# A change to a kernel

A Trainium2 kernel in Tile for eight cores. Each change is traced through the code before it is run; then its result is given, and at the end why.

## The reference

~~~python
import numpy as np
import jax
import jax.numpy as jnp
def _softmax(x, axis=-1):
    return jax.nn.softmax(x, axis=axis)
def _gelu(x):
    return jax.nn.gelu(x, approximate=True)
def _silu(x):
    return jax.nn.silu(x)
def _sigmoid(x):
    return jax.nn.sigmoid(x)
def _layernorm(x, axis=-1, eps=1e-05):
    m = jnp.mean(x, axis=axis, keepdims=True)
    v = jnp.var(x, axis=axis, keepdims=True)
    return (x - m) / jnp.sqrt(v + eps)
def _scatter_add(tgt, idx, src, axis=0):
    return tgt.at[idx].add(src)
def _segment_sum(src, seg, n):
    return jax.ops.segment_sum(src, seg, n)
kernel_name = 'mk_adj_preln_d2_adj_r2_2010b6'
def setup_float32(seed: int=0):
    np.random.seed(seed)
    _w = jnp.asarray
    def _rec_inputs():
        import jax
        import jax.numpy as jnp
        _gk = jax.random.key(0)
        x = -0.000929 + 1 * jax.random.normal(jax.random.fold_in(_gk, 1), (8192, 64), jnp.float32)
        _a = jax.random.bernoulli(jax.random.fold_in(_gk, 2), 0.000244141, (8192, 8192))
        _a = jnp.logical_or(_a, jnp.swapaxes(_a, -1, -2))
        _a = jnp.logical_or(_a, jnp.eye(8192, dtype=bool))
        _af = _a.astype(jnp.float32)
        _af = _af * jax.random.uniform(jax.random.fold_in(_gk, 3), (8192, 8192), jnp.float32, 0.05, 1)
        adj = _af
        return (x, adj)
    x, adj = _rec_inputs()
    def _L0_gnn_setup():
        import jax, jax.numpy as jnp
        import numpy as np
        P_DROP = 0.1
        key = jax.random.key(0)
        k1, k2, k3 = jax.random.split(key, 3)
        N, D = (8192, 64)
        x = jax.random.normal(k1, (N, D), dtype=jnp.float32)
        adj = jax.random.uniform(k2, (N, N), dtype=jnp.float32)
        u = jax.random.uniform(k3, (N, D), dtype=jnp.float32)
        return {'x': x, 'adj': adj, 'u': u}
    _L0_gnn_all = _L0_gnn_setup()
    _L0_gnn_in = {k: v for k, v in _L0_gnn_all.items() if k in ('u',)}
    del _L0_gnn_all
    def _L1_gnn_setup():
        import jax, jax.numpy as jnp
        import numpy as np
        N = 8192
        F_IN = 64
        F_OUT = 64
        key = jax.random.key(0)
        k1, k2, k3 = jax.random.split(key, 3)
        inp = jax.random.normal(k1, (N, F_IN), dtype=jnp.float32)
        adj = jax.random.uniform(k2, (N, N), dtype=jnp.float32)
        limit = np.sqrt(6.0 / (F_IN + F_OUT)).astype(np.float32)
        W = jax.random.uniform(k3, (F_IN, F_OUT), dtype=jnp.float32, minval=-limit, maxval=limit)
        b = jnp.zeros((F_OUT,), dtype=jnp.float32)
        return {'input': inp, 'adj': adj, 'W': W, 'b': b}
    _L1_gnn_all = _L1_gnn_setup()
    _L1_gnn_in = {k: v for k, v in _L1_gnn_all.items() if k in ('W', 'b')}
    del _L1_gnn_all
    return {'x': x, 'adj': adj, 'L0_gnn_u': _L0_gnn_in['u'], 'L1_gnn_W': _L1_gnn_in['W'], 'L1_gnn_b': _L1_gnn_in['b']}
def reference_float32(x, adj, L0_gnn_u, L1_gnn_W, L1_gnn_b):
    import jax
    import jax.numpy as jnp
    def _L0_gnn_ref(x, adj, u):
        import jax, jax.numpy as jnp
        import numpy as np
        P_DROP = 0.1
        keep = (u >= P_DROP).astype(x.dtype)
        x_drop = x * keep / (1.0 - P_DROP)
        return jnp.matmul(adj, x_drop)
    def _L1_gnn_ref(input, adj, W, b):
        import jax, jax.numpy as jnp
        import numpy as np
        N = 8192
        F_IN = 64
        F_OUT = 64
        h = input @ W
        out = adj @ h + b
        return out
    h = jnp.maximum(_layernorm(x, axis=-1), 0.0)
    x = x + _L0_gnn_ref(h, adj, L0_gnn_u)
    h = jnp.maximum(_layernorm(x, axis=-1), 0.0)
    x = x + _L1_gnn_ref(h, adj, L1_gnn_W, L1_gnn_b)
    return x
_drawn_inputs = setup_float32
def setup_float32(seed=0):
    import zlib
    import numpy as np
    out = dict(_drawn_inputs(seed))
    spreads = {'L1_gnn_b': (0.0, 0.1)}
    factors = {}
    for name, (base, spread) in spreads.items():
        noise = np.random.default_rng([zlib.crc32(name.encode()), seed]).standard_normal(out[name].shape)
        drawn = base * np.exp(spread * noise) if base else spread * noise
        out[name] = jnp.asarray(drawn.astype(out[name].dtype))
    for name, factor in factors.items():
        out[name] = (out[name] * factor).astype(out[name].dtype)
    return out
def setup_inputs():
    return {k: jnp.asarray(v).astype(jnp.bfloat16) for k, v in setup_float32(0).items()}
def reference(**inputs):
    out = reference_float32(**{k: v.astype(jnp.float32) for k, v in inputs.items()})
    return jax.tree.map(lambda v: v.astype(jnp.bfloat16), out)
~~~

## The kernel

This version passes the check below.

~~~python
from concourse import mybir
F32 = mybir.dt.float32
BF16 = mybir.dt.bfloat16
ALU = mybir.AluOpType
AX = mybir.AxisListType
ACTF = mybir.ActivationFunctionType
ALL = [list(range(8))]
def input_shard_spec():
    return {}
LAST = ((0, 3), (3, 2), (5, 2), (7, 1))
def plan():
    MM, HALF, FLIP = 34, 3200, 602
    flips, t, free = {}, 2500, 8300
    for c in range(8):
        t += 2900 if c == 1 else 364 if c > 1 else 0
        for R0, n in ((0, 4), (4, 4)) if c < 7 else LAST:
            t += HALF * n // 4
            free = max(free + (900 if R0 == 0 and 0 < c < 7 else 0), t + 1000)
            for R in range(R0, R0 + n):
                free += FLIP
                flips[c, R] = free
    last = t
    cuts = lambda c: ((0, 4), (4, 2), (6, 1), (7, 1)) if c < 7 else ((0, 3), (3, 2), (5, 1), (6, 1), (7, 1))
    ready = {("l1", c, R0, n): max(13200, flips[c, R0 + n - 1] + 180) for c in range(8) for R0, n in cuts(c)}
    cost = lambda op: {"l1": op[-1] * 8 * MM, "l2": 4 * MM}.get(op[0], 120)
    rank = lambda op: (0,) if op[0] in ("turn", "project") else (1, op[1], op[2]) if op[0] == "l1" else (2, op[2], op[1], op[3]) if op[2] < 6 else (2, 6 + op[1] // 4, op[2], op[1])
    now, order = 0, []
    while ready:
        able = [op for op in ready if ready[op] <= now]
        if not able:
            now = min(ready.values())
            continue
        op = min(able, key=rank)
        del ready[op]
        order.append(op)
        now += cost(op)
        if op[0] == "l1" and op[2] + op[3] == 8:
            ready["turn", op[1]] = now + (900 if op[1] != 6 else 1250)
        elif op[0] == "turn":
            ready["project", op[1]] = now + 330
        elif op[0] == "project":
            j = op[1]
            sent = now + 700
            seen = sent + 1100 + (min(3600, last - sent) if sent < last else 0)
            for i in range(8):
                for h in range(2):
                    ready["l2", i, j, h] = max(seen, flips[i, 4 * h + 3] + 180)
    return order
def kernel(tc, ins, outs):
    import concourse.bass as bass
    from concourse.masks import make_identity
    nc = tc.nc
    x, adj, u = ins["x"], ins["adj"], ins["L0_gnn_u"]
    W, b = ins["L1_gnn_W"], ins["L1_gnn_b"]
    out = outs[0]
    D = 64
    with (
        tc.sbuf_pool(name="const", bufs=1) as const,
        tc.sbuf_pool(name="nat", bufs=3) as natp,
        tc.sbuf_pool(name="tail", bufs=1) as tailp,
        tc.sbuf_pool(name="work", bufs=2) as work,
        tc.sbuf_pool(name="once", bufs=1) as once,
        tc.psum_pool(name="pl", bufs=2) as pl,
        tc.psum_pool(name="pa", bufs=1) as pap,
    ):
        xs = const.tile([128, 8, D], BF16, name="xs")
        us = const.tile([128, 8, D], BF16, name="us")
        ws = const.tile([D, D], BF16, name="ws")
        bs = const.tile([128, D], BF16, name="bs")
        identb = const.tile([128, 128], BF16, name="identb")
        adjT = [const.tile([128, 8, 4, 256], BF16, name=f"adjT{c}") for c in range(8)]
        h1m = const.tile([128, 8 * D], BF16, name="h1m")
        h1a = const.tile([128, 8, 8 * D], BF16, name="h1a")
        g2m = [const.tile([128, D], BF16, name=f"g2m{c}") for c in range(8)]
        g2a = [const.tile([128, 8, D], BF16, name=f"g2a{c}") for c in range(8)]
        om = [const.tile([128, 2 * D], BF16, name=f"om{g}") for g in range(4)]
        oa = [const.tile([128, 8, 4 * D], BF16, name=f"oa{g}") for g in range(2)]
        x1 = const.tile([128, 8, D], F32, name="x1")
        mhalf = const.tile([128, 1], F32, name="mhalf")
        eps = const.tile([128, 1], F32, name="eps")
        acc2 = [pap.tile([128, 2, D], F32, name=f"acc2{g}") for g in range(4)]
        with tc.collective(
            replica_groups=ALL, shared_outs=[h1a[:]] + [g[:] for g in g2a] + [o[:] for o in oa], sems=11
        ) as cc:
            sems = list(cc.sems)
            def send(dst, src, k):
                cc.remote_dma_broadcast_einops(dst[:], src[:], remote_sem=sems[k], repeat="R p f -> S p R f")
            pid = nc.partition_id()
            nc.gpsimd.memset(eps[:], 1e-5)
            nc.gpsimd.memset(mhalf[:], -0.5)
            make_identity(nc, identb[:])
            def alloc(c, h):
                if c < 7:
                    return [(4 * h, 4, natp.tile([128, 4, 1024], BF16, name="nat"))]
                return [(R, n, tailp.tile([128, 4, 256 * n], BF16, name=f"tail{R}")) for R, n in (LAST[:2], LAST[2:])[h]]
            rows = adj[:, :].rearrange("(s R i c) (a j) -> c a R i s j", s=4, R=8, i=32, c=8, a=4)
            def load(c, tiles, order=(0, 2, 1, 3)):
                for R, n, nat in tiles:
                    for a in order:
                        lo = 256 * R
                        nc.sync.dma_start(out=nat[32 * a:32 * a + 32], in_=rows[c, a, bass.ds(pid, 1), :, :, lo:lo + 256 * n].rearrange("R i s j -> (R i) s j"))
            def flip(c, tiles):
                tf = adjT[c][:].rearrange("p R t i -> p (R t i)").bitcast(F32).rearrange("p (R t s i) -> p R t s i", R=8, t=4, s=4)
                for R0, n, nat in tiles:
                    natf = nat[:].bitcast(F32).rearrange("p s (R j t) -> p R t s j", R=n, t=4)
                    for R in range(n):
                        nc.vector.transpose(out=tf[:, R0 + R], in_=natf[:, R])
            def l1(c, acc, R0, n):
                for R in range(R0, R0 + n):
                    for cj in range(8):
                        t, r = cj // 2, cj % 2
                        lhsT = adjT[c][:, R, t, :].rearrange("p (i r) -> p r i", r=2)[:, r, :]
                        nc.tensor.matmul(acc[:], lhsT, h1a[:, R, cj * D:cj * D + D], start=False, stop=(R == 7 and cj == 7))
            started = [False] * 4
            def l2(i, j, h):
                t, r = j // 2, j % 2
                for R in range(4 * h, 4 * h + 4):
                    lhsT = adjT[i][:, R, t, :].rearrange("p (i r) -> p r i", r=2)[:, r, :]
                    nc.tensor.matmul(acc2[i // 2][:, i % 2, :], lhsT, g2a[j][:, R, :], start=not started[i // 2], stop=(j == 7 and R == 7), skip_group_check=True)
                    started[i // 2] = True
            def h1():
                st = work.tile([128, 8, 6], F32, name="st8")
                mv = work.tile([128, 8, 2], F32, name="mv8")
                rs = work.tile([128, 8], F32, name="rs8")
                xc = once.tile([128, 8, D], F32, name="xc")
                keep = once.tile([128, 8, D], BF16, name="keep")
                nc.gpsimd.tensor_scalar(out=keep[:], in0=us[:], scalar1=0.1, scalar2=None, op0=ALU.is_ge)
                for c in range(8):
                    nc.vector.bn_stats(out=st[:, c, :], in_=xs[:, c, :])
                for c in range(8):
                    nc.vector.bn_aggr(out=mv[:, c, :], in_=st[:, c, :])
                nc.scalar.activation(rs[:], mv[:, :, 1], ACTF.Sqrt, bias=eps[:])
                nc.vector.tensor_tensor(out=xc[:], in0=xs[:], in1=mv[:, :, 0:1].to_broadcast([128, 8, D]), op=ALU.subtract)
                nc.vector.scalar_tensor_tensor(out=xc[:], in0=xc[:], scalar=0.0, in1=keep[:], op0=ALU.max, op1=ALU.mult)
                nc.vector.tensor_scalar_mul(rs[:], rs[:], 0.9)
                nc.vector.reciprocal(rs[:], rs[:])
                nc.vector.tensor_tensor(out=h1m[:].rearrange("p (c d) -> p c d", d=D), in0=xc[:], in1=rs[:].unsqueeze(2).to_broadcast([128, 8, D]), op=ALU.mult)
                return h1m
            def send_h1():
                send(h1a, h1m, 0)
                cc.wait_inc(sems[0], 16, acquire=[h1a[:]])
            def ln(c, acc):
                hc = work.tile([128, D], BF16, name="hc")
                rs = work.tile([128, 1], F32, name="rs")
                if c == 6:
                    sm = work.tile([128, 1], F32, name="sm")
                    sq = work.tile([128, D], F32, name="sq")
                    v = work.tile([128, 1], F32, name="v")
                    nc.scalar.activation(x1[:, c, :], acc[:], ACTF.Copy, accum_out=sm[:])
                    nc.gpsimd.tensor_scalar(out=sm[:], in0=sm[:], scalar1=-1.0 / D, scalar2=None, op0=ALU.mult)
                    nc.scalar.activation(hc[:], acc[:], ACTF.Relu, bias=sm[:])
                    nc.scalar.activation(sq[:], acc[:], ACTF.Square, bias=sm[:], accum_out=v[:])
                    nc.gpsimd.tensor_scalar(out=v[:], in0=v[:], scalar1=1.0 / D, scalar2=1e-5, op0=ALU.mult, op1=ALU.add)
                    nc.gpsimd.tensor_tensor(out=rs[:], in0=v[:], in1=mhalf[:], op=ALU.pow)
                    return hc, rs
                nm = work.tile([128, 1], F32, name="nm")
                sc = work.tile([128, D], F32, name="sc")
                st = work.tile([128, 6], F32, name="st")
                mv = work.tile([128, 2], F32, name="mv")
                nc.vector.tensor_scalar(out=sc[:], in0=acc[:], scalar1=-1.0 / D, scalar2=None, op0=ALU.mult, op1=ALU.add, accum_out=nm[:])
                nc.vector.tensor_scalar(out=hc[:], in0=acc[:], scalar1=nm[:], scalar2=0.0, op0=ALU.add, op1=ALU.max)
                nc.vector.bn_stats(out=st[:], in_=acc[:])
                nc.vector.bn_aggr(out=mv[:], in_=st[:])
                nc.vector.tensor_scalar(out=rs[:], in0=mv[:, 1:2], scalar1=1e-5, scalar2=None, op0=ALU.add)
                nc.vector.reciprocal(rs[:], rs[:])
                return hc, rs
            def turn(hc):
                pT = pap.tile([D, 128], BF16, name="pT")
                nc.tensor.transpose(pT[:], hc[:], identb[:])
                hT = work.tile([D, 128], BF16, name="hT")
                nc.scalar.copy(hT[:], pT[:])
                return hT
            def rest(c, acc, rs):
                if c != 6:
                    nc.scalar.activation(rs[:], rs[:], ACTF.Sqrt)
            def project(c, acc, hT, rs):
                pg = pap.tile([128, D], F32, name="pg")
                nc.tensor.matmul(pg[:], hT[:], ws[:], start=True, stop=True)
                nc.scalar.mul(g2m[c][:], pg[:], rs[:])
                send(g2a[c], g2m[c], 1 + c)
                cc.wait_inc(sems[1 + c], 16, acquire=[g2a[c][:]])
                if c != 6:
                    nc.scalar.copy(x1[:, c, :], acc[:])
                nc.gpsimd.tensor_tensor(out=x1[:, c, :], in0=x1[:, c, :], in1=bs[:], op=ALU.add)
            E = mybir.EngineType
            with tc.manual_schedule(engines={E.PE, E.DVE, E.Activation, E.Pool, E.SP}):
                halves = [(c, h) for c in range(8) for h in range(2)]
                nats = {}
                def take():
                    if halves:
                        c, h = halves.pop(0)
                        nats[c, h] = alloc(c, h)
                        return c, nats[c, h]
                def fetch():
                    if (p := take()):
                        load(*p)
                first = take()
                load(*first, order=(0,))
                rows8 = lambda t, p: t[:, :].rearrange("(s R i c) d -> R s i (c d)", s=4, R=8, c=8)[bass.ds(p, 1)].rearrange("R s i f -> (R s) i f")
                nc.sync.dma_start(out=xs[:].rearrange("p c d -> p (c d)"), in_=rows8(x, pid))
                nc.scalar.dma_start(out=us[:].rearrange("p c d -> p (c d)"), in_=rows8(u, pid))
                load(*first, order=(2, 1, 3))
                fetch()
                h1()
                gate = take()
                nc.vector.memset(gate[1][0][2][:, 0, 0:2], 0.0)
                send_h1()
                load(*gate)
                nc.scalar.dma_start(out=ws[:], in_=W[:, :])
                nc.scalar.dma_start(out=bs[:], in_=b[None, :].to_broadcast([128, D]))
                accs, hcs, hTs = {}, {}, {}
                flipped = {}
                for op in plan():
                    kind, c = op[0], op[1]
                    if kind == "l1":
                        R0, n = op[2:]
                        if R0 == 0:
                            accs[c] = pl.tile([128, D], F32, name="acc")
                            nc.tensor.matmul(accs[c][:], identb[:], xs[:, c, :], start=True, stop=False)
                        while flipped.get(c, 0) < R0 + n:
                            h = 0 if c not in flipped else 1
                            flip(c, nats[c, h])
                            flipped[c] = sum(nats[c, h][-1][:2])
                            fetch()
                        l1(c, accs[c], R0, n)
                        if R0 + n == 8:
                            hcs[c] = ln(c, accs[c])
                    elif kind == "turn":
                        hTs[c] = turn(hcs[c][0])
                        rest(c, accs[c], hcs[c][1])
                    elif kind == "project":
                        project(c, accs[c], hTs[c], hcs[c][1])
                    else:
                        l2(*op[1:])
                        if op[2] == 7 and op[3] == 1 and c % 2 == 1:
                            g = c // 2
                            nc.vector.tensor_tensor(out=om[g][:].rearrange("p (c d) -> p c d", d=D), in0=acc2[g][:], in1=x1[:, c - 1:c + 1, :], op=ALU.add)
                            slot = oa[g // 2][:, :, 2 * D * (g % 2):2 * D * (g % 2) + 2 * D]
                            send(slot, om[g], 9 + g // 2)
                            if g % 2 == 1:
                                cc.wait_inc(sems[9 + g // 2], 32, acquire=[oa[g // 2][:]])
                ov = out[:, :].rearrange("(s R i g c) d -> g s i R (c d)", s=4, R=8, g=2, c=4)
                with tc.If(pid == 0):
                    for g in range(2):
                        for a in range(4):
                            (nc.sync if a % 2 == 0 else nc.scalar).dma_start(out=ov[g, a], in_=oa[g][32 * a:32 * a + 32])
~~~

## The check

Each version is built for the chip and then run in the instruction-level simulator with its race detector on. The run must end, and the outputs must be finite and agree with the reference within bounds. A version can fail by a data race, a semaphore race, a deadlock, NaN or inf, wrong values, a read of memory that it has not written, or a refusal by the build. The simulator fills memory that was never written with NaN and refuses most reads of bytes that still belong to an earlier tile. Tile gives a tile its slot at its first write; tiles of one tag take their slots in the order in which the code first writes them, while other ready work may be reordered; a deadlock over slots is found when the kernel is built. The race detector takes semaphore waits and drains, with what follows from them, as order. Queue order serves between TensorE's matmuls and transposes, except in the row-tile case below; on another engine it does not order a compute instruction's write after an earlier compute instruction's read, whatever the distance. It also counts as data races, when nothing orders them, two engines on one PSUM bank and 32-partition quadrant, reads included; two matmuls from different row tiles of one tiling mode into one bank and quadrant; and two Pool instructions in which different Q7 cores both read or both write the same 16 partitions, the cores being counted from each operand's start partition. A wait on an engine's compute instruction covers its earlier compute instructions. Most reads of SBUF or PSUM bytes last written under another tensor's name are refused, padding included.

## Change 1, to the kernel above

~~~diff
--- before.py
+++ after.py
@@ -9,19 +9,19 @@
     return {}
 LAST = ((0, 3), (3, 2), (5, 2), (7, 1))
 def plan():
-    MM, HALF, FLIP = 34, 3200, 602
-    flips, t, free = {}, 2500, 8300
+    MM, HALF, FLIP = 36, 3200, 602
+    flips, t, free = {}, 2700, 9300
     for c in range(8):
         t += 2900 if c == 1 else 364 if c > 1 else 0
         for R0, n in ((0, 4), (4, 4)) if c < 7 else LAST:
             t += HALF * n // 4
-            free = max(free + (900 if R0 == 0 and 0 < c < 7 else 0), t + 1000)
+            free = max(free + (1450 if R0 == 0 and 0 < c < 7 else 0), t + 1100)
             for R in range(R0, R0 + n):
                 free += FLIP
                 flips[c, R] = free
     last = t
     cuts = lambda c: ((0, 4), (4, 2), (6, 1), (7, 1)) if c < 7 else ((0, 3), (3, 2), (5, 1), (6, 1), (7, 1))
-    ready = {("l1", c, R0, n): max(13200, flips[c, R0 + n - 1] + 180) for c in range(8) for R0, n in cuts(c)}
+    ready = {("l1", c, R0, n): max(13500, flips[c, R0 + n - 1] + 180) for c in range(8) for R0, n in cuts(c)}
     cost = lambda op: {"l1": op[-1] * 8 * MM, "l2": 4 * MM}.get(op[0], 120)
     rank = lambda op: (0,) if op[0] in ("turn", "project") else (1, op[1], op[2]) if op[0] == "l1" else (2, op[2], op[1], op[3]) if op[2] < 6 else (2, 6 + op[1] // 4, op[2], op[1])
     now, order = 0, []
@@ -99,12 +99,16 @@
                     for a in order:
                         lo = 256 * R
                         nc.sync.dma_start(out=nat[32 * a:32 * a + 32], in_=rows[c, a, bass.ds(pid, 1), :, :, lo:lo + 256 * n].rearrange("R i s j -> (R i) s j"))
+            after = []
             def flip(c, tiles):
                 tf = adjT[c][:].rearrange("p R t i -> p (R t i)").bitcast(F32).rearrange("p (R t s i) -> p R t s i", R=8, t=4, s=4)
                 for R0, n, nat in tiles:
                     natf = nat[:].bitcast(F32).rearrange("p s (R j t) -> p R t s j", R=n, t=4)
                     for R in range(n):
                         nc.vector.transpose(out=tf[:, R0 + R], in_=natf[:, R])
+                        while after:
+                            rs = after.pop()
+                            nc.vector.reciprocal(rs[:], rs[:])
             def l1(c, acc, R0, n):
                 for R in range(R0, R0 + n):
                     for cj in range(8):
@@ -153,26 +157,33 @@
                     nc.gpsimd.tensor_scalar(out=v[:], in0=v[:], scalar1=1.0 / D, scalar2=1e-5, op0=ALU.mult, op1=ALU.add)
                     nc.gpsimd.tensor_tensor(out=rs[:], in0=v[:], in1=mhalf[:], op=ALU.pow)
                     return hc, rs
-                nm = work.tile([128, 1], F32, name="nm")
-                sc = work.tile([128, D], F32, name="sc")
                 st = work.tile([128, 6], F32, name="st")
                 mv = work.tile([128, 2], F32, name="mv")
-                nc.vector.tensor_scalar(out=sc[:], in0=acc[:], scalar1=-1.0 / D, scalar2=None, op0=ALU.mult, op1=ALU.add, accum_out=nm[:])
-                nc.vector.tensor_scalar(out=hc[:], in0=acc[:], scalar1=nm[:], scalar2=0.0, op0=ALU.add, op1=ALU.max)
+                if c == 7:
+                    nm = work.tile([128, 1], F32, name="nm")
+                    sc = work.tile([128, D], F32, name="sc")
+                    nc.vector.tensor_scalar(out=sc[:], in0=acc[:], scalar1=-1.0 / D, scalar2=None, op0=ALU.mult, op1=ALU.add, accum_out=nm[:])
+                    nc.vector.tensor_scalar(out=hc[:], in0=acc[:], scalar1=nm[:], scalar2=0.0, op0=ALU.add, op1=ALU.max)
                 nc.vector.bn_stats(out=st[:], in_=acc[:])
                 nc.vector.bn_aggr(out=mv[:], in_=st[:])
-                nc.vector.tensor_scalar(out=rs[:], in0=mv[:, 1:2], scalar1=1e-5, scalar2=None, op0=ALU.add)
-                nc.vector.reciprocal(rs[:], rs[:])
-                return hc, rs
+                if c < 7:
+                    nc.vector.tensor_scalar(out=hc[:], in0=acc[:], scalar1=mv[:, 0:1], scalar2=0.0, op0=ALU.subtract, op1=ALU.max)
+                    nc.scalar.activation(rs[:], mv[:, 1:2], ACTF.Sqrt, bias=eps[:])
+                    after.append(rs)
+                    return hc, rs
+                return hc, (rs, mv)
             def turn(hc):
                 pT = pap.tile([D, 128], BF16, name="pT")
                 nc.tensor.transpose(pT[:], hc[:], identb[:])
                 hT = work.tile([D, 128], BF16, name="hT")
                 nc.scalar.copy(hT[:], pT[:])
                 return hT
-            def rest(c, acc, rs):
-                if c != 6:
-                    nc.scalar.activation(rs[:], rs[:], ACTF.Sqrt)
+            def finish(c, rs):
+                if c == 7:
+                    rs, mv = rs
+                    nc.scalar.activation(rs[:], mv[:, 1:2], ACTF.Sqrt, bias=eps[:])
+                    nc.vector.reciprocal(rs[:], rs[:])
+                return rs
             def project(c, acc, hT, rs):
                 pg = pap.tile([128, D], F32, name="pg")
                 nc.tensor.matmul(pg[:], hT[:], ws[:], start=True, stop=True)
@@ -226,8 +237,12 @@
                         if R0 + n == 8:
                             hcs[c] = ln(c, accs[c])
                     elif kind == "turn":
+                        if after:
+                            flip(c + 1, nats[c + 1, 0])
+                            flipped[c + 1] = 4
+                            fetch()
                         hTs[c] = turn(hcs[c][0])
-                        rest(c, accs[c], hcs[c][1])
+                        hcs[c] = hcs[c][0], finish(c, hcs[c][1])
                     elif kind == "project":
                         project(c, accs[c], hTs[c], hcs[c][1])
                     else:
~~~

### Trace

**1. Hunks in order.**
- `plan()` constants: `MM` 34→36, start `t` 2500→2700, `free` 8300→9300, gap 900→1450, `t + 1000`→`t + 1100`, floor 13200→13500. These touch only the order of the ops.
- `after = []` and, in `flip`, a `while after` loop that issues a DVE `reciprocal` on a queued `rs`.
- `ln`: `nm`/`sc` only for c == 7. For c < 7 (bar 6), `hc` comes from `mv[:, 0:1]`, Act writes `rs` by Sqrt with `bias=eps`, and `rs` is appended to `after`. For c == 7 the pair `(rs, mv)` is returned.
- `rest` is removed and `finish` added.
- Loop: at "turn", if `after` is non-empty, `flip(c + 1, nats[c + 1, 0])`, `flipped[c + 1] = 4`, `fetch()`. `hcs[c]` is rebuilt with the result of `finish`.

**2. Plan times by hand.**
- c=0: t=5900, free=max(9300, 7000)=9300, so flips are 9902 to 11708. Then t=9100, and flips reach 14116.
- c=1: t=15200, free=max(15566, 16300)=16300, so flips[1,3]=18708. Then t=18400, free=19500, flips[1,7]=21908.
- c=2: free=max(23358, 23064)=23358, so 25766, then 28672.
- c=3: 32530, 35436. c=4: 39294, 42200. c=5: 46058, 48964. c=6: 52822, 55728.
- c=7: 57890 (R=2), 59094 (R=4), 60488 (R=6), 61090 (R=7).

**3. Does a "turn" of c always precede the first "l1" of c+1?**
- For c=0, l1 runs 13500→14652→15228→15516→15804. Turn 0 is ready at 16704 and project 0 at about 17154. l1(1,0,4) is ready at 18888, so turn comes first.
- For middle c, the last l1 starts near flips[c,7]+180 and turn follows about 1200 later (288 + 900). l1(c+1,0,4) waits for at least flips[c,7]+1450+2408+180. An l2 of 144 in between delays turn only slightly, since turn has rank 0.
- For c=6, turn is ready near 55728+180+288+1250=57446, and l1(7,0,3) at 58070.

So `after` is non-empty at turns 0 to 5, each time holding exactly `rs` of that c.

**4. Could the turn flip repeat a half or name a missing one?** `flip` drains `after`, so a non-empty `after` at turn c means no flip since `ln(c)`. Before `ln(c)`, could half (c+1, 0) have been flipped? That needs an l1 of c+1, whose ready time is later and whose rank is lower than that of c. It could not. `nats[c + 1, 0]` exists: `first`=(0,0), `fetch` gives (0,1), `gate`=(1,0), and every flip is followed by one `fetch`, so takes stay three ahead. The largest index is c+1=6, because `ln(6)` and `ln(7)` append nothing. Hence 4 is the right count; only c=7 has another split.

**5. The later while loop.** At l1(1,0,4) `flipped[1]`=4, 4 < 4 is false, nothing is flipped. At l1(1,4,2), 4 < 6, `c in flipped` gives h=1, and `sum((4, 4, ...)[:2])` = 8. For c=7, l1(7,0,3) flips half 0 (tail0, tail3) and sets 5; l1(7,3,2) has 5 < 5 false; l1(7,5,1) flips half 1 to 8. Each half is flipped once.

**6. Slots of `nat`.** Half k occupies one of three slots and half k+3 is fetched straight after the flip of k. The new `fetch()` keeps that pairing. At turn 0 the flip is of k=2, and the fetch is of k=5, i.e. (2,1); k=3 and k=4 are already loading. The slot wait is on transposes already issued on DVE. No cycle.

**7. Can an l2 read `adjT[i]` before its flip is issued in the code?** l2(i,j,0) is ready no earlier than flips[i,3]+180, equal to l1(i,0,4), and l1 has the better rank. l2(i,j,1) ties with l1(i,7,1), while l1(i,4,2) was earlier. For i=7, l2(7,j,0) is ready at 58492+180=58672, before l1(7,3,2) at 59274. Is R=3 flipped then? l1(7,0,3) at 58070 already issued the whole of `nats[7,0]`, R 0 to 4. This closes.

**8. Group ends.** j=7 l2 ops all become ready at one `seen`, after all flips. Rank (2, 6+i//4, j, i) puts j=6 before j=7 within a half and i even before odd, with h=0 first by insertion. The `om[g]` sum at i odd, j=7, h=1 therefore follows all matmuls of its bank. `started` still gives one `start=True` per `acc2` bank, which fits the Trainium skill's PSUM page: `first_mm` only on the first matmul in a shared bank.

**9. Values of `rs` and `hc`.** Before: (var+eps), reciprocal, sqrt. Now: sqrt(var+eps), then reciprocal; the same number. `hc` = max(acc − mean, 0) matches max(acc + nm, 0). `mv[:, 0:1]` is the mean, as `h1` also uses it. Operand legality: `acc` is the only PSUM tensor, the pointer scalar is fp32 in SBUF, `hc` goes to SBUF in bf16. `eps` is [128, 1], written by the Pool memset, under the same name.

**10. Is `rs` final when `project` multiplies by it?** For c = 0 to 5, `ln` issues the Act Sqrt, turn c issues the first transpose of c+1 and then `nc.vector.reciprocal(rs[:], rs[:])`, and project c comes after turn c. Tile sees the write before the read and places semaphores. For c=6 `finish` returns the Pool result untouched. For c=7, `rs, mv = rs` unpacks, Sqrt and reciprocal follow, and the returned `rs` goes into `hcs[7]`.

**11. Cycles across queues.** DVE: `hc`, transpose R=0 of c+1, reciprocal (waits for Sqrt), transposes. Act: Sqrt (waits for `bn_aggr`/`mv`), `hT` copy (waits for PE), `g2m` multiply (waits for reciprocal). PE transpose waits only for `hc`, ahead of the flip on DVE. The transpose waits for a load issued two flips ago on SP, whose slot was freed by earlier DVE work. Nothing earlier in a queue needs anything later.

**12. Work tags and banks.** `rs` first writes run 0, 1, ..., 6, 7; `rs` of 7 is first written in `finish` and needs the slot of 5, released by project 5, long before. `mv` of c=7 stays live until `finish`; no later tile takes its tag. `nm`/`sc` keep their sizes, so SBUF does not grow. PSUM stays at 4+2+1+1=8 banks. `acc` of c+2 follows project c's copy to `x1`. DVE and Act no longer need `acc` together in `ln` except through Tile's bank ordering.

**13. Semaphores.** Sends and `wait_inc` keep indices 0 to 10 and their counts. All cores run the same `plan()`, with project j before any l2 on `g2a[j]`. No remote wait changes its place relative to its send.

**14. Weighing.** No fault appeared. The riskiest new access is the deferred in-place reciprocal of `rs`, since a missed drain would give `project` a square root instead. It is closed by `if after: flip(c + 1, nats[c + 1, 0])` ahead of every project of c ≤ 5. The forecast is a pass.

Verdict before the run: it passes the check (chance of passing: 93 in 100).

### Result

The version passed the check.

## Why change 1 passed

A near version gave wrong values:

~~~text
AssertionError: relative error 7.150837e-01 > 2e-2
assert 0.7150836645659944 < 0.02
~~~

From that version to this one:

~~~diff
--- before.py
+++ after.py
@@ -238,4 +238,8 @@
                             hcs[c] = ln(c, accs[c])
                     elif kind == "turn":
+                        if after:
+                            flip(c + 1, nats[c + 1, 0])
+                            flipped[c + 1] = 4
+                            fetch()
                         hTs[c] = turn(hcs[c][0])
                         hcs[c] = hcs[c][0], finish(c, hcs[c][1])
~~~

The change splits the scale `rs` into two parts. For c = 0 to 5, `ln` writes only `ACTF.Sqrt` of variance plus `eps` and does `after.append(rs)`. The inverse is taken later by `nc.vector.reciprocal(rs[:], rs[:])` inside `flip`. `project` then reads `rs` in `nc.scalar.mul(g2m[c][:], pg[:], rs[:])`.

The order of the trace decides which value it reads. The semaphores follow the writes already traced, so a reciprocal traced after `project` is ordered after that read. This follows from the code and from Tile's dependency tracking.

Here the turn branch does `if after:` and calls `flip(c + 1, nats[c + 1, 0])`, whose first transpose is followed by the drain. Every "project" comes after its "turn".

The near version lacks those four lines. Its next flip is at the first "l1" of c+1. By `plan()`, project 0 is ready at 17154 and l1(1,0,4) at 18888. For c = 1 to 5, project is ready about 1818 after `flips[c, 7]`, and the next first "l1" 4038 after. So six of the eight blocks were multiplied by the standard deviation instead of its inverse. The values stayed finite and nothing raced, which fits `relative error 7.150837e-01 > 2e-2`.

`flipped[c + 1] = 4` and the paired `fetch()` keep the half from being flipped twice and keep the loads in step. No chip run is shown.

The trace in hindsight. Step 10, with the order from step 3, decided it, and step 14 names the very failure of the near version: "a square root instead". Two side statements in step 11 are false. "a load issued two flips ago": from k=3 on, half k is loaded just after the flip of k-3, so three flips ago; half (2,0), k=4, is loaded after flip k=1, and half (1,0), k=2, which turn 0 flips, is loaded before any flip into a slot that no earlier half held. "PE transpose waits only for `hc`": it also waits for the single `pT` slot, released by the previous `nc.scalar.copy(hT[:], pT[:])`, which is earlier work, so no cycle arises. The last sentence of step 12, "DVE and Act no longer need `acc` together in `ln`", names a difference that does not exist: for every c but 6, only DVE reads `acc` in `ln`, before and after the change. The times of steps 2, 3 and 7 recount correctly. The result settles the doubts about cycles and slots.

To carry over. When a change moves the last in-place step of a value into a queue drained by another routine, check for each block that the drain is traced before the value's reader; tracked dependencies protect the traced order, even when that order is wrong.
